# A change to a kernel

A Trainium2 kernel in raw Bass. Each change is traced through the code before it is run; then its result is given, and at the end why.

## The inputs

The reference program's inputs, by name, type and shape:

~~~text
x: float32 [8, 256, 128]
ctx_1024: float32 [8, 256, 128]
g_xattn: float32 [2]
g_ffn: float32 [2]
L0_xattn_Wq: float32 [128, 128]
L0_xattn_bq: float32 [128]
L0_xattn_Wk: float32 [128, 128]
L0_xattn_bk: float32 [128]
L0_xattn_Wv: float32 [128, 128]
L0_xattn_bv: float32 [128]
L0_xattn_Wo: float32 [128, 128]
L0_xattn_bo: float32 [128]
L0_ffn_integration_weight: float32 [128]
L0_ffn_mu: float32 [128]
L0_ffn_router_w1: float32 [128, 32]
L0_ffn_router_b1: float32 [32]
L0_ffn_router_w2: float32 [32, 8]
L0_ffn_router_b2: float32 [8]
L0_ffn_halt_w1: float32 [128, 32]
L0_ffn_halt_b1: float32 [32]
L0_ffn_halt_w2: float32 [32, 1]
L0_ffn_halt_b2: float32 [1]
L0_ffn_expert_w1: float32 [8, 256, 64]
L0_ffn_expert_b1: float32 [8, 64]
L0_ffn_expert_w2: float32 [8, 64, 384]
L0_ffn_expert_b2: float32 [8, 384]
L0_ffn_shared_w1: float32 [256, 64]
L0_ffn_shared_b1: float32 [64]
L0_ffn_shared_w2: float32 [64, 384]
L0_ffn_shared_b2: float32 [384]
L0_ffn_shared_weight: float32 []
L0_ffn_refine_w1: float32 [128, 256]
L0_ffn_refine_b1: float32 [256]
L0_ffn_refine_w2: float32 [256, 128]
L0_ffn_refine_b2: float32 [128]
L1_ffn_Wr: float32 [128, 8]
L1_ffn_br: float32 [8]
L1_ffn_W1: float32 [8, 128, 512]
L1_ffn_b1: float32 [8, 512]
L1_ffn_W2: float32 [8, 128, 512]
L1_ffn_b2: float32 [8, 512]
L1_ffn_W3: float32 [8, 512, 128]
L1_ffn_b3: float32 [8, 128]
~~~

## The kernel

This version passes the check below. Parts that the changes do not touch are left out, as marked.

~~~python
import math
from contextlib import ExitStack
import concourse.bass as bass
from concourse import mybir
F32 = mybir.dt.float32
F32R = mybir.dt.float32r
BF16 = mybir.dt.bfloat16
U32 = mybir.dt.uint32
U16 = mybir.dt.uint16
I32 = mybir.dt.int32
F8 = mybir.dt.float8e4
ALU = mybir.AluOpType
# ... lines 13 to 17 left out
NT = T // P
# ... lines 19 to 32 left out
ROWS = 6 * HD
# ... lines 34 to 44 left out
ROW = D + 2
# ... lines 46 to 48 left out
EARLY_CHUNKS = 2
EARLY = (2 * EARLY_CHUNKS * CH - E * (P - 1) + P - 1) // P
# ... lines 51 to 53 left out
GR = 2 * TC
# ... lines 55 to 57 left out
        self.engine, self.semaphore, self.n = engine, semaphore, 0
# ... lines 59 to 63 left out
def flamingo(nc, a, out):
    ctx = ExitStack()
    with ctx:
# ... lines 67 to 188 left out
        before, ones = route_b[:, 0:P], route_b[:, P:2 * P]
        seen = sc("seen", [P, NC + 1, E], BF16)
        xp = sc("xp", [P, NT, 2, ROW])
# ... lines 192 to 199 left out
        place = sc("place", [P, GR, E])
# ... lines 201 to 348 left out
        early_rows = sem("early_rows")
        late_rows = sem("late_rows")
# ... lines 351 to 379 left out
        TOTAL_AT = RANK_AT + NC * GR * E
        TOTAL_OF = {EARLY_CHUNKS - 1: 0, NC - 1: 1}
# ... lines 382 to 434 left out
        def _(sp):
# ... lines 436 to 470 left out
            def stack_in(c):
                sp.wait_ge(stacked_out, 96 * (c + 1))
                cols = stacked_columns(c)
                for h in range(2):
                    rows = slice(64 * h, 64 * h + ROWS)
                    view = stacked.rearrange("s (p a d) r n -> s a (d r) p n", a=2, d=HD)
                    sp.dma_start(qs[rows, :, cols], view[0, h, :, :, cols]).then_inc(stacks_in[c], 16)
                    sp.dma_start(ks[rows, :, cols], view[1, h, :, :, cols]).then_inc(stacks_in[c], 16)
# ... lines 479 to 512 left out
            for dst, src in ((wr[:], a["wr"]), (br[:], a["br"].partition_broadcast(P)), (b3[:], a["b3"]), (iota8[:], a["iota8"]),
                             (route_f[:], a["route_f"]), (route_b[:].bitcast(U16), a["route_b"]), (seen[:, 0, :].bitcast(U16), a["seen0"]),
                             (xp[:, :, :, D:D + 1].rearrange("p t k o -> p (t k) o").bitcast(U32), a["home"])):
# ... lines 516 to 539 left out
            sp.wait_ge(early_rows, 16 * GR * EARLY_CHUNKS)
# ... lines 541 to 549 left out
            sp.wait_ge(late_rows, 16 * GR * (NC - EARLY_CHUNKS))
# ... lines 551 to 568 left out
        def _(pool):
# ... lines 570 to 598 left out
            def scale_weights():
# ... lines 600 to 604 left out
                for i in range(3):
# ... lines 606 to 608 left out
                    for k in range(2):
                        rows = choice_rows[:, 3 * k + i:3 * k + i + 1]
                        if i == 0:
                            steps.then(nc.gpsimd.tensor_scalar(eb2_rows[:, k, :], part, rows, None, ALU.mult))
                        else:
                            steps.then(nc.gpsimd.tensor_scalar(eb2_parts[:, 1, :], part, rows, None, ALU.mult))
# ... lines 615 to 629 left out
                steps.then(nc.gpsimd.tensor_tensor(sw2_parts[HID:P, 1, :], sw2[HID:P, :], sw2[HID:P, :], ALU.subtract))
                steps.wait()
                nc.gpsimd.tensor_tensor(hw2_parts[96:P, :], hw2[96:P, :], hw2_parts[96:P, :], ALU.subtract).then_inc(shared_parts, 1)
                pool.wait_ge(shared_parts, 1)
            for b in range(B):
                if b % BC == 0:
                    pool.wait_ge(v_ready, b // BC + 1)
                if b >= BC:
                    pool.wait_ge(pv_done, GROUPS * (b - BC + 1))
                for s in range(2):
                    dst = v_aug[:, b % BC].rearrange("p k (g a j) c -> p (k g) a j c", a=2, j=4)
                    src = v_all[:, 2 * b:2 * b + 2].rearrange("p t (g a j) d -> p (t g) a j d", a=2, j=4)
                    nc.gpsimd.tensor_copy(dst[:, :, s, :, 16 * s:16 * s + HD], src[:, :, s]).then_inc(v_aug_ready, 1)
                if b == 1:
                    add_output_bias()
                    scale_weights()
                if b == 3:
                    split_shared_weights()
                if b > BC and b % BC == 0:
                    rstd_of_chunk(1, b // BC - 2)
            rstd_of_chunk(1, NC - 2)
            pool.wait_ge(y_psum, B)
            nc.gpsimd.memset(route, 0.0).then_inc(route_zero, 1)
            pool.wait_ge(route_zero, 1)
            steps.then(nc.gpsimd.tensor_scalar(halt_h[0:32, :, :], identb[0:32, 0:1].rearrange("p (c n) -> p c n", c=1).to_broadcast([32, NC, CH]), 0.0, None, ALU.mult))
            steps.wait()
            rstd_of_chunk(1, NC - 1)
            def split_shared(n):
                c, both = n % NC, sig_a[:, n % 3, :]
                pool.wait_ge(gelu_done, 5 * n + 5)
                nc.gpsimd.tensor_tensor(shared_h[HID:P, c, :], both[0:HID, :], shared_h[0:HID, c, :], ALU.subtract).then_inc(shared_split, 1)
                pool.wait_ge(shared_split, 2 * n + 1)
                nc.gpsimd.tensor_tensor(halt_h[32:HID, c, :], both[HID:96, :], halt_h[HID:96, c, :], ALU.subtract).then_inc(shared_split, 1)
                pool.wait_ge(shared_split, 2 * n + 2)
            for c in range(NC):
                pool.wait_ge(gap_ready, c + 1)
                tc = slice(c * TC, (c + 1) * TC)
                nc.gpsimd.tensor_tensor(exp_gap[:, tc], euler[:, 0:TC], gap[:, tc], ALU.pow).then_inc(exp_gap_ready, 1)
                if c in (1, L):
                    pool.wait_ge(exp_gap_ready, c + 1)
                    split_shared(c // 2)
            for c in range(NC):
                pool.wait_ge(chosen_ready, 8 + 4 * c)
                pool.wait_ge(chosen_odd_ready, 4 * c)
                for j in range(4):
                    pool.wait_ge(masked_first, 4 * c + j + 1)
                    h1 = hidden[:, c, 1, j, :]
                    nc.gpsimd.tensor_tensor(h1, h1, chosen[:, 1, j, c, :], ALU.mult).then_inc(masked_second, 1)
                if c < 2:
                    pool.wait_ge(masked_second, 4 * c + 4)
                    split_shared(2 + c)
            for c in range(NC):
                n = NC + c
                for j in range(4):
                    e = 4 * n + j
                    pool.wait_ge(gelu_done, 5 * n + j + 1)
                    nc.gpsimd.tensor_tensor(hidden[:, c, 1, j, :], unmasked[:, e % 2, :], chosen[:, 1, j, c, :], ALU.mult).then_inc(masked_second, 1)
                pool.wait_ge(masked_second, 4 * n + 4)
                split_shared(n)
            for c in range(NC):
                if c == 2:
                    pool.wait_ge(state_ready, NC + 1)
                pool.wait_ge(xn_ready, norm_of(1, c))
                pool.wait_ge(xT_psum, NC + c + 1)
                pool.wait_ge(tg_ready, 1)
                steps.wait()
                xc = xn[:, c * TC:(c + 1) * TC, :]
                steps.then(nc.gpsimd.tensor_tensor(xc, xc, fb2[:].rearrange("p (o f) -> p o f", o=1).to_broadcast([P, TC, D]), ALU.add))
                steps.wait()
                steps.then(nc.gpsimd.tensor_scalar(xc, xc, tg[:, 2:3], None, ALU.mult))
                steps.wait()
                total = x[:, c * TC:(c + 1) * TC, :]
                nc.gpsimd.tensor_tensor(total, total, xc, ALU.add).then_inc(base_added, 1)
            rstd_of_chunk(2, 0)
            rstd_of_chunk(3, 0)
            rstd_of_chunk(2, 1)
            def send_rows(c, groups):
                pool.wait_ge(slots_ready, c + 1)
                pool.wait_ge(weighed, c + 1)
                pool.wait_ge(second_rows, c + 1)
                pool.wait_ge(xn_ready, norm_of(3, c))
# ... lines 711 to 716 stand in the diff
            pool.wait_ge(gap2_ready, 1)
            nc.gpsimd.tensor_tensor(w_top[:, 0:TC, 1], euler[:, 0:TC], gap2[:, 0:TC], ALU.pow).then_inc(w2nd_ready, 1)
            send_rows(0, range(0, 6))
            rstd_of_chunk(3, 1)
            send_rows(0, range(6, GR))
            rstd_of_chunk(2, 2)
            send_rows(1, range(0, 1))
            rstd_of_chunk(2, 3)
            send_rows(1, range(1, GR))
            rstd_of_chunk(3, 2)
            rstd_of_chunk(3, 3)
            for c in range(EARLY_CHUNKS, NC):
                send_rows(c, range(GR))
            for j in range(BLOCKS):
                pool.wait_ge(yb_ready, j + 1)
                home = xb[:, j % X_BUFS, D:D + 1].bitcast(U32)
                nc.gpsimd.indirect_dma_start(sorted_y, bass.IndirectOffsetOnAxis(ap=home, axis=0), yb[:, j % X_BUFS, :],
                                             None).then_inc(yb_out[j % X_BUFS], 16)
        @block.scalar
        def _(act):
            for dst, src in ((qk_bias, a["qk_bias"]), (gates, a["gates"]), (bv, a["bv"].partition_broadcast(P)),
                             (bo, a["bo"].partition_broadcast(P)), (wo, a["wo"])):
                act.dma_start(dst[:], src).then_inc(consts_in, 16)
            def keep_columns(c):
                act.wait_ge(xT_psum, c + 1)
                nc.scalar.copy(xT[:, chunk(c)], projection_bank(c, "columns")).then_inc(xT_ready, 1)
            def keep_projection(c, s):
                act.wait_ge((q_psum, k_psum)[s], c + 1)
                if c == L:
                    act.wait_ge(parts_ready, 1)
                ps = projection_bank(c, ("queries", "keys")[s])
                nc.scalar.activation(qk[:, c % L, s, :], ps, ACT.Identity, bias=qk_bias[:, s:s + 1]).then_inc(qk_high, 1)
                nc.scalar.activation(parts[:, c, s, 2, :], ps, ACT.Identity, bias=qk_bias[:, s:s + 1]).then_inc(qk_high, 1)
            keep_columns(0)
            act.wait_ge(consts_in, 16 * N_CONSTS)
            for c in range(2):
                if c:
                    keep_columns(c)
                keep_projection(c, 1)
                keep_projection(c, 0)
            for p in range(PAIRS):
                act.wait_ge(stack_psum, max(STACKED.index(r) for r in range(p + 1)) + 1)
                nc.scalar.activation(stacks[0:66 + ROWS, :, p, 0:S], bank[4 + p % 4][0:66 + ROWS, :].rearrange("p (s n) -> p s n", s=2),
                                     ACT.Identity, bias=gates[0:66 + ROWS, 4:5]).then_inc(first_stacks, 1)
            nc.scalar.activation(tg[:], gates[:, 0:4], ACT.Tanh).then_inc(tg_ready, 1)
            keep_columns(2)
            keep_projection(2, 1)
            def copy_columns(c):
                act.wait_ge(xT_psum, NC + c + 1)
                act.wait_ge(v_aug_ready, 4 * (c + 1))
                nc.scalar.copy(xT[:, chunk(c)], bank[min(c, 2)][:]).then_inc(xT_ready, 1)
            for n, (what, b, h) in enumerate(slots):
                act.wait_ge(s2_ready, n + 1)
                if what == "max":
                    if b:
                        act.wait_ge(max_rows_in[h], 64 * b)
                    nc.scalar.copy(maxT[:, h, :], s2[n % 2].bitcast(BF16)[0:16, 0:S]).then_inc(exp_done, 1)
                    if n == 0:
                        keep_projection(2, 0)
                        keep_columns(L)
                        keep_projection(L, 1)
                    if n == 1:
                        keep_projection(L, 0)
                else:
                    g = GROUPS * b + h // 4
                    if h % 4 == 0 and g >= 2:
                        act.wait_ge(pv_done, g - 1)
                    nc.scalar.activation(probs[:, g % 2, h % 4, :, :], s2[n % 2].rearrange("p (k q) -> p k q", k=2), ACT.Exp,
                                         scale=float(HD) ** -0.5).then_inc(exp_done, 1)
                    if b == B - 1 and h in COPY_AFTER:
                        copy_columns(COPY_AFTER.index(h))
            act.wait_ge(weights_in, 16 * N_WEIGHTS)
            steps = Chain(act, act_step)
            def shared_gelus(n):
                ps = bank[(5 * n + 4) % 2]
                if n >= 3:
                    act.wait_ge(shared_split, 2 * n - 4)
                steps.then(nc.scalar.activation(sig_a[0:96, n % 3, :], ps[0:96, :], ACT.Gelu, bias=sb1[0:96, 0:1]))
                steps.then(nc.scalar.activation(shared_h[0:HID, n % NC, :], ps[0:HID, :], ACT.Gelu, bias=sb1[0:HID, 0:1]))
                steps.wait()
                nc.scalar.activation(halt_h[HID:P, n % NC, :], ps[HID:P, :], ACT.Gelu, bias=sb1[HID:P, 0:1]).then_inc(gelu_done, 1)
            def first_gelu(c, j):
                m = 5 * c + j
# ... lines 800 to 804 left out
            def router_gelu(rows, n):
                act.wait_ge(router_psum, n)
                nc.scalar.activation(router_h[rows, :], bank[3][rows, :], ACT.Gelu, bias=rb1[rows, 0:1]).then_inc(router_h_ready, 1)
# ... lines 808 to 878 left out
            def copy_rows(c):
                act.wait_ge(xn_ready, norm_of(3, c))
                tc = slice(c * TC, (c + 1) * TC)
                nc.scalar.copy(xp[:, tc, 1, 0:D], xp[:, tc, 0, 0:D]).then_inc(second_rows, 1)
# ... lines 883 to 980 left out
        def _(dve):
# ... lines 982 to 995 left out
            def layer_norm_rows(c):
                dve.wait_ge(rstd_ready, turn(3, c))
                for t in range(c * TC, (c + 1) * TC):
                    last = nc.vector.tensor_scalar(xp[:, t, 0, 0:D], x[:, t, :], meanvar[:, t, 0:1], rstd[:, t:t + 1],
# ... lines 1000 to 1348 left out
            def weights_of(c):
                tc = slice(c * TC, (c + 1) * TC)
                first, second, exps = xp[:, tc, 0, D + 1], xp[:, tc, 1, D + 1], w_top[:, tc, 1]
# ... lines 1352 to 1358 left out
            def slots_of(c):
# ... lines 1360 to 1363 left out
                ranks = bank[7][:, RANK_AT + c * GR * E:RANK_AT + (c + 1) * GR * E].rearrange("p (g e) -> p g e", e=E)
# ... lines 1365 to 1367 left out
                steps.then(nc.vector.tensor_reduce(slot_f[:, c * GR:(c + 1) * GR], place[:], AX.X, ALU.add))
                steps.wait()
                nc.vector.tensor_copy(slot[:, c * GR:(c + 1) * GR], slot_f[:, c * GR:(c + 1) * GR]).then_inc(slots_ready, 1)
# ... lines 1371 to 1474 left out
            steps.then(nc.vector.tensor_tensor(shares[:], is_top[:], xp[:, :, :, D + 1:ROW].to_broadcast([P, NT, 2, E]),
# ... lines 1476 to 1507 left out
        def _(pe):
# ... lines 1509 to 1535 left out
            def stack_pairs(*pairs):
                for s in range(2):
                    for i in range(3):
                        for p in pairs:
                            rows = slice(32 * (p // 2), 32 * (p // 2) + 32)
                            last = nc.tensor.matmul(bank[4 + p % 4][:, s * S:(s + 1) * S], stack_sel[rows, p % 2, s, i, :], parts[rows, 0, s, i, 0:S],
# ... lines 1542 to 1563 left out
            def scores_by_key(b, h):
# ... lines 1565 to 1569 left out
                rows = slice(64 * (h % 2), 64 * (h % 2) + ROWS + 2)
                for k in range(2):
                    last = nc.tensor.matmul(s2[n % 2][:, k * S:(k + 1) * S],
                                            ks[rows, h // 2, b * S + k * P:b * S + (k + 1) * P],
                                            qs[rows, h // 2, b * S:(b + 1) * S], start=True, stop=True)
# ... lines 1575 to 1916 left out
            def rows_to_columns(c):
# ... lines 1918 to 1922 left out
                for t in range(TC):
                    last = nc.tensor.transpose(rows_bank(c)[:, t * P:(t + 1) * P], xp[:, c * TC + t, 0, 0:D], ident[:])
# ... lines 1925 to 1944 left out
            def route_ranks(c):
# ... lines 1946 to 1949 left out
                at = RANK_AT + c * GR * E
                tops = is_top[:, c * TC:(c + 1) * TC, :, :].rearrange("p t k e -> p (t k) e")
                dst = bank[7][:, at:at + GR * E].rearrange("p (g e) -> p g e", e=E)
                nc.tensor.matmul(dst, before, tops, start=True, stop=False)
                nc.tensor.matmul(dst, ones, seen[:, c:c + 1, :].to_broadcast([P, GR, E]), start=False, stop=False)
                for g in range(GR - 1):
                    last = nc.tensor.matmul(dst[:, g + 1:GR, :], ones, tops[:, g:g + 1, :].to_broadcast([P, GR - 1 - g, E]),
                                            start=False, stop=(g == GR - 2))
# ... lines 1958 to 2048 left out
def lay_out(i, np):
# ... lines 2050 to 2072 left out
    for s, rows in enumerate(((0, 1, 2, 2, 1, 2), (2, 2, 2, 1, 1, 0))):
        for r, part in enumerate(rows):
# ... lines 2075 to 2134 left out
~~~

## The check

Each version is built for the chip and then run in the instruction-level simulator with its race detector on. The run must end, and the outputs must be finite and agree with the reference within bounds. A version can fail by a data race, a semaphore race, a deadlock, NaN or inf, wrong values, a read of memory that it has not written, or a refusal by the build. The simulator fills memory that was never written with NaN and refuses most reads of bytes that still belong to an earlier tile.

## Change 1, to the kernel above

~~~diff
--- before.py
+++ after.py
@@ -711,6 +711,9 @@
                 pool.wait_ge(small2_in, 16 * N_SMALL2)
                 pool.wait_ge(slots_cleared, 16)
                 for g in groups:
+                    sent = GR * (c - EARLY_CHUNKS) + g
+                    if sent > 0 and sent % 4 == 0:
+                        pool.wait_ge(late_rows, 16 * sent)
                     t, k = c * TC + g // 2, g % 2
                     nc.gpsimd.indirect_dma_start(sorted_x, bass.IndirectOffsetOnAxis(ap=slot[:, 2 * t + k:2 * t + k + 1], axis=0),
                                                  xp[:, t, k, :], None).then_inc(early_rows if c < EARLY_CHUNKS else late_rows, 16)
~~~

### Trace

1. There is one hunk, inside `send_rows(c, groups)` on the gpsimd queue. It adds a build-time integer `sent = GR * (c - EARLY_CHUNKS) + g`. When `sent > 0 and sent % 4 == 0`, it also adds `pool.wait_ge(late_rows, 16 * sent)` before the scatter of group `g`. It touches the semaphore `late_rows` and no buffer, bank, tag, shape or index. The lines for `t, k` and the scatter are unchanged.

2. Sizes. `EARLY_CHUNKS = 2` and `GR = 2 * TC`. The calls `range(0, 6)` and `range(6, GR)` show chunks of more than six groups. The definitions of TC and NC are left out. `rstd_of_chunk(2, 0..3)`, together with `keep_columns(2)` and `keep_columns(L)`, fits four chunks. A `bank` of 512 fp32 columns matches a chunk of 512 tokens, so TC = 4 and GR = 8 are taken as the worked numbers. The argument below holds for any GR.

3. Early calls: can the new wait fire for c = 0 or 1, where the scatter increments `early_rows` and never `late_rows`? For c = 0, `sent` runs from -16 to -9. For c = 1 it runs from -8 to -1. In general the largest is `-GR + GR - 1 = -1`. The test `sent > 0` is false every time, so the interleaved calls with `rstd_of_chunk` emit exactly the earlier instructions.

4. Late calls: are there enough earlier increments for each threshold? The loop is `for c in range(EARLY_CHUNKS, NC): send_rows(c, range(GR))`, so groups come in full and in order. First trip, c = 2, g = 0: `sent` = 0 and there is no wait. At c = 2, g = 4: `sent` = 4, the threshold is 64, and four scatters (g = 0..3) with `.then_inc(..., 16)` stand ahead on the queue, giving 64. At c = 3, g = 0: the threshold is 128, with eight ahead giving 128. At c = 3, g = 4: the threshold is 192, with twelve ahead giving 192. On the last trip, g = 7, `sent` = 15 and there is no wait. In general `sent` is the number of late scatters already issued, so the wait asks for all of them and never for its own scatter or a later one. An off-by-one would show here as a threshold above the issued sum, and none does.

5. Could a threshold be met by a mixture of increments, as when two DMAs in flight share one semaphore? The Trainium skill's DMA page warns that such a wait can pass early because a later DMA's engine completions fill the count. That needs more increments issued than the threshold. Here the total that can have been posted when the wait runs is exactly `16 * sent`, since the next scatter is issued by this same sequencer after the wait. The value is reached only by full completion of all of them, whatever order they finish in. Each wait therefore has one set of increments that can satisfy it.

6. Does any other producer add to `late_rows`? The only other printed use is `sp.wait_ge(late_rows, 16 * GR * (NC - EARLY_CHUNKS))`, which is 256 with the worked numbers. That equals the sum of the 16 late scatters. The total is unchanged, so SP still passes only after all of them. No clear of this semaphore is printed.

7. Can blocking the Pool queue close a cycle? The wait depends on scatters already past `slots_ready`, `weighed`, `second_rows`, `xn_ready` and the small-input and slot-clear waits. These scatters need no later Pool instruction to finish. The Pool work held back is the remaining late scatters and the `yb_ready` loop. SP's `early_rows` wait is fed by scatters issued before any new wait. SP's `late_rows` wait is only delayed. No edge runs from a held instruction back to an issued scatter.

8. Data and names. `sorted_x`, `slot` and `xp` are accessed as before with additional ordering, so no ordering is lost. `late_rows` is created by `sem("late_rows")` in the enclosing scope and was already used in this function. `sent` is a Python int with no other use printed. A `wait_ge` on Pool is a form this queue already uses.

9. Forecast. The riskiest addition is the wait on a semaphore that several outstanding DMAs share. It is closed by the loop order with `16 * sent` equal to everything issued. No fault was found in the printed lines; the cost should be only some lost overlap among late scatters.

Verdict before the run: it passes the check (chance of passing: 96 in 100).

### Result

The version passed the check. It also gave the right result on a Trainium2 chip.

## Why change 1 passed

A near version failed with a semaphore race:

~~~text
SemaphoreRace: Pool (I-1991) waits for semaphore $206 early_rows >= 16, which can be met by Pool (I-1982) (incremented it to 16) and also by Pool (I-1988) (incremented it to 48): on hardware the wait may pass after either.
~~~

From that version to this one:

~~~diff
--- before.py
+++ after.py
@@ -711,12 +711,11 @@
                 pool.wait_ge(small2_in, 16 * N_SMALL2)
                 pool.wait_ge(slots_cleared, 16)
-                rows = early_rows if c < EARLY_CHUNKS else late_rows
                 for g in groups:
+                    sent = GR * (c - EARLY_CHUNKS) + g
+                    if sent > 0 and sent % 4 == 0:
+                        pool.wait_ge(late_rows, 16 * sent)
                     t, k = c * TC + g // 2, g % 2
-                    before_it = GR * (c % EARLY_CHUNKS) + g
-                    if before_it > 2:
-                        pool.wait_ge(rows, 16 * (before_it - 2))
                     nc.gpsimd.indirect_dma_start(sorted_x, bass.IndirectOffsetOnAxis(ap=slot[:, 2 * t + k:2 * t + k + 1], axis=0),
-                                                 xp[:, t, k, :], None).then_inc(rows, 16)
+                                                 xp[:, t, k, :], None).then_inc(early_rows if c < EARLY_CHUNKS else late_rows, 16)
             pool.wait_ge(gap2_ready, 1)
             nc.gpsimd.tensor_tensor(w_top[:, 0:TC, 1], euler[:, 0:TC], gap2[:, 0:TC], ALU.pow).then_inc(w2nd_ready, 1)
~~~

The risk sits in `pool.wait_ge(late_rows, 16 * sent)`: several scatters add 16 each to one semaphore and can finish in any order. The wait stays sound because its threshold is the sum of every late scatter issued before it. The late loop `for c in range(EARLY_CHUNKS, NC): send_rows(c, range(GR))` sends whole chunks in order, so `sent = GR * (c - EARLY_CHUNKS) + g` counts exactly those scatters. The value is reached only when all have finished. For c below `EARLY_CHUNKS`, `sent` is at most -1, so no wait on `late_rows` precedes the early scatters.

The near version waited for `16 * (before_it - 2)`, two scatters short of what had been issued. At `before_it` = 3 that is 16 with three scatters outstanding. The message names `early_rows >= 16` and two Pool instructions, one taking the count to 16 and one to 48, which is three increments. Any of the three could supply the 16, so passing does not prove that the first scatter landed. The Trainium skill's DMA page gives the reason: a later DMA's engine completions can fill a shared count. The deciding rule is that a wait on a semaphore that several in-flight DMAs increment by 16 each is unambiguous only if each increment it does not count is ordered after the wait or after the increments it counts; here the full issued total ensures that. The right result on the chip does not by itself prove the ordering.

The trace in hindsight. The forecast was right. Step 5 decided it, with step 4's count: the threshold equals everything issued, so no mixture of completions can meet it early. Step 3 correctly kept the early chunks out. Step 2's GR = 8 and four chunks were inferred because the definitions are left out; the general counts in steps 3 and 4 hold for any GR, though the worked 256, and the values of c and g at which 128 and 192 fall, rest on the inferred sizes. Step 6 spoke only for printed uses of `late_rows`; the pass leaves no sign of another producer upsetting the waits in the simulator. Step 7's claim that no cycle closes is borne out by the run ending.

To carry over. When a throttle wait is added on a semaphore that several in-flight DMAs increment, check that its threshold equals the sum of all increments issued before it, or that each increment left out is ordered after those counted; a threshold that leaves out an increment without that order can be met by the wrong ones.
